# Six-bank PSUM ring for the first layer's column sums, with the edge-table set-up products moved into the remaining two banks

A Trainium2 kernel in raw Bass, reviewed for correctness before it was run.

## The reference

~~~python
import numpy as np
import jax
import jax.numpy as jnp
def _softmax(x, axis=-1):
    return jax.nn.softmax(x, axis=axis)
def _gelu(x):
    return jax.nn.gelu(x, approximate=True)
def _silu(x):
    return jax.nn.silu(x)
def _sigmoid(x):
    return jax.nn.sigmoid(x)
def _layernorm(x, axis=-1, eps=1e-05):
    m = jnp.mean(x, axis=axis, keepdims=True)
    v = jnp.var(x, axis=axis, keepdims=True)
    return (x - m) / jnp.sqrt(v + eps)
def _scatter_add(tgt, idx, src, axis=0):
    return tgt.at[idx].add(src)
def _segment_sum(src, seg, n):
    return jax.ops.segment_sum(src, seg, n)
kernel_name = 'mk_gnn_resnorm_d2_gnn_r8_ed14ac'
def setup_inputs(seed: int=0):
    np.random.seed(seed)
    _w = jnp.asarray
    def _rec_inputs():
        import jax
        import jax.numpy as jnp
        _gk = jax.random.key(seed)
        x = -0.0003713 + 1 * jax.random.normal(jax.random.fold_in(_gk, 1), (6250, 256), jnp.float32)
        _s = jax.random.randint(jax.random.fold_in(_gk, 2), (50000,), 0, 6250, jnp.int32)
        _d = jax.random.randint(jax.random.fold_in(_gk, 3), (50000,), 0, 6250, jnp.int32)
        _loop = jnp.arange(6250, dtype=jnp.int32)
        src = jnp.concatenate([_s, _d, _loop])
        dst = jnp.concatenate([_d, _s, _loop])
        _o = jnp.argsort(dst, stable=True)
        src = src[_o]
        dst = dst[_o]
        edge_type_8 = jax.random.randint(jax.random.fold_in(_gk, 12), (106250,), 0, 8, jnp.int32)
        return (x, src, dst, edge_type_8)
    x, src, dst, edge_type_8 = _rec_inputs()
    def _L0_gnn_setup():
        import jax, jax.numpy as jnp
        import numpy as np
        N_NODES = 6250
        N_EDGES = 100000
        D_IN = 256
        D_OUT = 256
        key = jax.random.key(seed)
        k1, k2, k3, k4 = jax.random.split(key, 4)
        bound = 1.0 / np.sqrt(D_IN)
        vertex_features = jax.random.normal(k1, (N_NODES, D_IN), dtype=jnp.float32)
        edge_index = jax.random.randint(k2, (2, N_EDGES), 0, N_NODES, dtype=jnp.int32)
        w0 = jax.random.uniform(k3, (D_IN, D_OUT), minval=-bound, maxval=bound, dtype=jnp.float32)
        w1 = jax.random.uniform(k4, (D_IN, D_OUT), minval=-bound, maxval=bound, dtype=jnp.float32)
        return {'vertex_features': vertex_features, 'edge_index': edge_index, 'w0': w0, 'w1': w1}
    _L0_gnn_all = _L0_gnn_setup()
    _L0_gnn_in = {k: v for k, v in _L0_gnn_all.items() if k in ('w0', 'w1')}
    del _L0_gnn_all
    def _L1_gnn_setup():
        import jax, jax.numpy as jnp
        import numpy as np
        N, E, R, H, D = (3750, 37500, 8, 8, 32)
        IN_F = 256
        NEG_SLOPE = 0.2
        key = jax.random.key(seed)
        k = jax.random.split(key, 6)
        x = jax.random.normal(k[0], (N, IN_F), dtype=jnp.float32)
        W = jax.random.normal(k[1], (R, H * D, IN_F), dtype=jnp.float32) * 0.05
        attn_src = jax.random.normal(k[2], (H, D), dtype=jnp.float32) * 0.1
        attn_dst = jax.random.normal(k[3], (H, D), dtype=jnp.float32) * 0.1
        edge_index = jax.random.randint(k[4], (2, E), 0, N, dtype=jnp.int64) if jax.config.read('jax_enable_x64') else jax.random.randint(k[4], (2, E), 0, N, dtype=jnp.int32)
        edge_type = jax.random.randint(k[5], (E,), 0, R, dtype=edge_index.dtype)
        return dict(x=x, W=W, attn_src=attn_src, attn_dst=attn_dst, edge_index=edge_index, edge_type=edge_type)
    _L1_gnn_all = _L1_gnn_setup()
    _L1_gnn_in = {k: v for k, v in _L1_gnn_all.items() if k in ('W', 'attn_src', 'attn_dst')}
    del _L1_gnn_all
    return {'x': x, 'src': src, 'dst': dst, 'edge_type_8': edge_type_8, 'L0_gnn_w0': _L0_gnn_in['w0'], 'L0_gnn_w1': _L0_gnn_in['w1'], 'L1_gnn_W': _L1_gnn_in['W'], 'L1_gnn_attn_src': _L1_gnn_in['attn_src'], 'L1_gnn_attn_dst': _L1_gnn_in['attn_dst']}
def reference(x, src, dst, edge_type_8, L0_gnn_w0, L0_gnn_w1, L1_gnn_W, L1_gnn_attn_src, L1_gnn_attn_dst):
    import jax
    import jax.numpy as jnp
    def _L0_gnn_ref(vertex_features, edge_index, w0, w1):
        import jax, jax.numpy as jnp
        import numpy as np
        N_NODES = 6250
        N_EDGES = 100000
        D_IN = 256
        D_OUT = 256
        w0_features = vertex_features @ w0
        w1_features = vertex_features @ w1
        dst, src = (edge_index[0], edge_index[1])
        messages = w1_features[src]
        neighbours = jax.ops.segment_sum(messages, dst, num_segments=vertex_features.shape[0])
        return jax.nn.relu(w0_features + neighbours)
    def _L1_gnn_ref(x, W, attn_src, attn_dst, edge_index, edge_type):
        import jax, jax.numpy as jnp
        import numpy as np
        N, E, R, H, D = (3750, 37500, 8, 8, 32)
        IN_F = 256
        NEG_SLOPE = 0.2
        n = x.shape[0]
        r = W.shape[0]
        h, d = attn_src.shape
        h_all = jnp.einsum('nf,rof->rno', x, W).reshape(r, n, h, d)
        src, dst = (edge_index[0], edge_index[1])
        h_src = h_all[edge_type, src]
        h_dst = h_all[edge_type, dst]
        scores = jnp.einsum('ehd,hd->eh', h_src, attn_src) + jnp.einsum('ehd,hd->eh', h_dst, attn_dst)
        scores = jnp.where(scores > 0, scores, NEG_SLOPE * scores)
        amax = jnp.maximum(jax.ops.segment_max(scores, dst, num_segments=n), 0.0)
        w = jnp.exp(scores - amax[dst])
        denom = jax.ops.segment_sum(w, dst, num_segments=n) + 1e-12
        w = w / denom[dst]
        msg = h_src * w[..., None]
        out = jax.ops.segment_sum(msg, dst, num_segments=n)
        return out.reshape(n, h * d)
    edge_index = jnp.stack([src, dst])
    x = _layernorm(x + _L0_gnn_ref(x, edge_index, L0_gnn_w0, L0_gnn_w1), axis=-1)
    x = _layernorm(x + _L1_gnn_ref(x, L1_gnn_W, L1_gnn_attn_src, L1_gnn_attn_dst, edge_index, edge_type_8), axis=-1)
    return x
_drawn_inputs = setup_inputs
def setup_inputs(seed=0):
    import zlib
    import numpy as np
    out = dict(_drawn_inputs(seed))
    spreads = {}
    factors = {}
    for name, (base, spread) in spreads.items():
        noise = np.random.default_rng([zlib.crc32(name.encode()), seed]).standard_normal(out[name].shape)
        drawn = base * np.exp(spread * noise) if base else spread * noise
        out[name] = jnp.asarray(drawn.astype(out[name].dtype))
    for name, factor in factors.items():
        out[name] = (out[name] * factor).astype(out[name].dtype)
    return out
~~~

## The kernel before

This version passed the check below.

Parts that the change does not touch are left out, as marked.

~~~python
from contextlib import ExitStack
import concourse.bass as bass
from concourse import mybir
P = 128
F32 = mybir.dt.float32
BF16 = mybir.dt.bfloat16
I32 = mybir.dt.int32
ALU = mybir.AluOpType
ACT = mybir.ActivationFunctionType
X = mybir.AxisListType.X
BIG = 1.0e30
NO_NODE = 8191.0
LN_EPS = 1e-5
DEN_EPS = 1e-12
SLOPE = 0.2
def graph_layers(nc, x, xT, src, dst, etype, w0, w1, W, WT, attn_src, attn_dst, out):
    N, D = x.shape
    E = src.shape[0]
    R = W.shape[0]
    H, HD = attn_src.shape
    DC = D // P
    NT = -(-N // P) + 1
    NT += NT % 2
    NP_ = NT * P
    ET = -(-E // P)
    TAIL = E - (ET - 1) * P
    B = P // H
    NB = -(-(ET + NT - 2) // B)
    STEPS = B * NB
    BLK = -(-STEPS // P)
    KP = BLK * P
    FULL = (ET - 1) // P
    REST = (ET - 1) - FULL * P
    RH = R * H
    AW = D + H
    KW = 2 * P + 2
    SLOTS = B + 1
    assert D == H * HD and B * H == P
    BK = NT // 2
    SPAN = 2 * P
    KR = BLK * P
    FULLR = E // KR
    PP = 4
    TB = PP * BLK
    NBT = -(-(-(-E // KR)) // PP)
    HC = P // 2
    WW = (TB * P + BK * (2 * HC - 2)) // HC
    COLS = -(-((E + BK * (P - 1)) // P) // 8) * 8
    NG = COLS // 4
    RING = 8
    OH = COLS // 2
    MASKED = 13
    assert WW <= P and COLS <= KR and OH <= 512 and E <= P * KR and NP_ * 512 < 2 ** 24
    def dram(name, shape, dt):
        return nc.dram_tensor(name, shape, dt, kind="Internal").ap()
    edge_rows_d = dram("edge_rows_d", [KP, 4 * P], F32)
    step_tile_d = dram("step_tile_d", [KP], I32)
    y_d = dram("y_d", [NP_, D], F32)
    ha_d = dram("ha_d", [NP_, R * AW], F32)
    x1_d = dram("x1_d", [NP_, D], F32)
    kl_d = dram("kl_d", [KP * H, KW], F32)
    feat_d = dram("feat_d", [3, KP * P], BF16)
    last_d = dram("last_d", [1 + KP], F32)
    first_d = dram("first_d", [KP + 1], F32)
    whole_d = dram("whole_d", [2, KP], F32)
    level_d = dram("level_d", [KP // B, 2 * H * SLOTS], F32)
    with ExitStack() as ctx:
        def sb(name, shape, dt):
            return ctx.enter_context(nc.sbuf_tensor(name, shape, dt))
        def sem(name):
            return ctx.enter_context(nc.semaphore(name))
        nodes = sb("nodes", [P, NT * AW], F32)
        RW = 25600
        region = sb("region", [P, RW], F32)
        ZW = 4864 + NT * RH
        edge_z = sb("edge_z", [P, ZW], F32)
        type_t = sb("type_t", [P, KP], F32)
        local_t = sb("local_t", [P, KP], F32)
        idx_t = sb("idx_t", [P, KP], I32)
        ident = sb("ident", [P, P], F32)
        iota_row = sb("iota_row", [P, P], F32)
        iota_n = sb("iota_n", [P, SPAN], F32)
# ... lines 83 to 87 left out
        iota8 = sb("iota8", [P, R], F32)
        tile_row = sb("tile_row", [1, KP], I32)
        bucket_row = sb("bucket_row", [1, KR], I32)
        wab = sb("wab", [P, DC, 2 * RH], F32)
        ps = ctx.enter_context(nc.psum_tensor("ps", [P, 8, 512], F32))
# ... lines 93 to 102 left out
        GA = 13312
# ... lines 104 to 276 left out
        ITN = NT // 2
        assert NT % 2 == 0
        SU = {}
        PS = {"wab": 1, "counts": 2, "v": 3, "wide": 3, "q": 8, "bucket": 9}
        IN = {"wab": 1, "v": 3, "wide": 7, "q": 9, "w_f": 10, "bucket": 12, "cells": 12}
# ... lines 282 to 307 left out
        AT = {"pads": 2, "rows": 12, "firsts": 16, "tiles": 20, "gather": 34, "local": 46, "turn": 50, "edges": 68,
              "square": 76, "borders": 92, "whole": 108, "links": 124}
        @block.vector
        def _(v):
# ... lines 312 to 416 left out
            def places_of(k):
                if k >= 3:
                    v.wait_ge(moved, k - 2)
                tiles = slice(TB * k, TB * k + TB)
                v.tensor_tensor(at[k % 3], iota_row[:, 0:HC].unsqueeze(1).to_broadcast([P, TB, HC]),
                                p_i[:, tiles].unsqueeze(2).to_broadcast([P, TB, HC]), ALU.is_equal).then_inc(at_made, 1)
            def windows_of(k):
                if k >= 4:
                    v.wait_ge(moved, k - 3)
                v.tensor_tensor(win[k % 4], iota_row[:, 0:WW].unsqueeze(1).to_broadcast([P, TB, WW]),
                                w_i[:, TB * k:TB * k + TB].unsqueeze(2).to_broadcast([P, TB, WW]),
                                ALU.is_equal).then_inc(win_v, 1)
            def halves_of(k):
                v.wait_ge(moved, k + 1)
                if k >= 2:
                    v.wait_ge(o_ps, k - 1)
                v.tensor_tensor(halves[k % 2][0:WW, :, :], ps[0:WW, 2 + k % 2, 0:HC].unsqueeze(1).to_broadcast([WW, 2, HC]),
                                sides[0:WW, :, k].unsqueeze(2).to_broadcast([WW, 2, HC]), ALU.mult).then_inc(halves_made, 1)
            for k in range(NBT):
                places_of(k)
# ... lines 437 to 440 left out
                if k == 1:
                    do(v.tensor_tensor(col_of, col_at.unsqueeze(1).to_broadcast([P, BLK, BK]),
                                       kf[:, 0:BLK].unsqueeze(2).to_broadcast([P, BLK, BK]), ALU.is_le))
                    do(v.tensor_reduce(b_f[:, 0:BLK], col_of, X, ALU.add))
                    do(v.tensor_scalar(b_f[:, 0:BLK], b_f[:, 0:BLK], -1.0, None, ALU.add))
                    SU["bucket"] = n[0]
            halves_of(NBT - 1)
            for h in range(2):
                v.wait_ge(sort_in, IN["cells"] + h + 1)
                v.tensor_scalar(y_idx[:, h * OH:(h + 1) * OH], cells_i[:, h * OH:(h + 1) * OH], 9, None,
                                ALU.logical_shift_right).then_inc(y_ready, 1)
            v.wait_ge(y_ready, 2)
            do(v.tensor_scalar(cells_i, cells_i, 511, None, ALU.bitwise_and))
            v.tensor_scalar(y_local, cells_i, -1.0, None, ALU.add).then_inc(y_ready, 1)
            def pad_rows():
                for a, pad in enumerate((int(NO_NODE), 0, 0)):
                    v.memset(rows_i[:, a, FULL, :], pad).then_inc(pads_set, 1)
            def edge_rows():
                v.wait_ge(edges_in, 16 * 13)
                for a in range(3):
                    last = v.tensor_copy(rows_f[:, :, a * P:(a + 1) * P], rows_i[:, a, :, :])
                do(last)
                do(v.scalar_tensor_tensor(out=rows_f[:, :, 3 * P:4 * P], in0=rows_f[:, :, P:2 * P], scalar=float(R),
                                          in1=rows_f[:, :, 2 * P:3 * P], op0=ALU.mult, op1=ALU.add))
                SU["rows"] = n[0]
                do(v.tensor_scalar(jfi[:, 0:BLK], rows_i[:, 0, :, 0], 7, None, ALU.logical_shift_right))
                do(v.tensor_copy(cf[:, 0:BLK], jfi[:, 0:BLK]))
                for b in range(BLK):
                    last = v.tensor_scalar(cf[:, b:b + 1], cf[:, b:b + 1], part[:, 0:1], float(P * b), ALU.add, ALU.add)
                do(last)
                SU["firsts"] = n[0]
            def step_tiles():
                v.wait_ge(firsts_made, 1)
                do(v.tensor_copy(firsts, ps[:, 4:6, :].rearrange("p a n -> p (a n)")[:, 0:KP]))
            def step_tiles_of(b):
                do(v.tensor_scalar(cmp[:, 1:ET], firsts[:, 1:ET], kf[:, b:b + 1], None, ALU.is_le))
                do(v.tensor_reduce(i_f[:, b:b + 1], cmp[:, 1:ET], X, ALU.add))
                if b == BLK - 1:
                    do(v.tensor_tensor(j_f[:, 0:BLK], kf[:, 0:BLK], i_f[:, 0:BLK], ALU.subtract))
                    do(v.tensor_scalar(j128[:, 0:BLK], j_f[:, 0:BLK], float(P), None, ALU.mult))
                    do(v.tensor_copy(i_i[:, 0:BLK], i_f[:, 0:BLK]))
                    do(v.tensor_copy(j_i[:, 0:BLK], j_f[:, 0:BLK]))
                    SU["tiles"] = n[0]
            def step_places():
                v.wait_ge(step_rows, 16 * BLK)
                for b in range(BLK):
                    last = v.tensor_scalar(step_local[:, b, :], step_f[:, b, 0:P], j128[:, b:b + 1], None, ALU.subtract)
                do(last)
                SU["local"] = n[0]
            def turned_places(b):
                v.wait_ge(tables_ps, b + 1)
                v.tensor_copy(local_t[:, b * P:b * P + P], ps[:, 6 + b % 2, 0:P]).then_inc(local_out, 1)
            def edge_features():
                v.wait_ge(rows_stored, 16)
                do(v.tensor_scalar(valid, step_local, 0.0, None, ALU.is_ge))
                do(v.scalar_tensor_tensor(out=valid, in0=step_local, scalar=float(P), in1=valid,
                                          op0=ALU.is_lt, op1=ALU.mult))
                do(v.scalar_tensor_tensor(out=dm[:, :, 1:P + 1], in0=step_f[:, :, 0:P], scalar=1.0, in1=valid,
                                          op0=ALU.add, op1=ALU.mult))
                do(v.memset(dm[:, :, 0:1], 0.0))
                SU["lasts"] = n[0]
                do(v.tensor_scalar(near, step_local, float(P), -1.0, ALU.min, ALU.max))
                do(v.tensor_tensor(square, near, near, ALU.mult))
                do(v.tensor_copy(feats[2], near))
            def square_digits():
                do(v.tensor_scalar(digit, square, 7, None, ALU.logical_shift_right))
                do(v.tensor_copy(feats[0], digit))
                do(v.tensor_scalar(digit, square, P - 1, None, ALU.bitwise_and))
                do(v.tensor_copy(feats[1], digit))
                SU["feats"] = n[0]
                ni, nd = square[:, 0, :], square[:, 1, :]
                nh, nf = near[:, 0, :], near[:, 1, :]
                c = near[:, 2, 0:4]
                do(v.tensor_tensor(ni, iota_row[:, :], iota_row[:, :], ALU.mult))
                do(v.tensor_scalar(c[:, 0:1], ident[:, 0:1], -2.0 * P, None, ALU.mult))
                do(v.scalar_tensor_tensor(out=c[:, 0:1], in0=ident[:, 1:2], scalar=-2.0, in1=c[:, 0:1],
                                          op0=ALU.mult, op1=ALU.add))
                do(v.tensor_tensor(c[:, 0:1], c[:, 0:1], ident[:, 4:5], ALU.add))
                do(v.tensor_scalar(c[:, 1:2], ident[:, 2:3], 4.0, None, ALU.mult))
                do(v.tensor_scalar(c[:, 2:3], ident[:, 3:4], -2.0 * P, None, ALU.mult))
                do(v.tensor_scalar(c[:, 3:4], ident[:, 4:5], -2.0, None, ALU.mult))
                do(v.tensor_scalar(nf, iota_row[:, :], c[:, 1:2], c[:, 0:1], ALU.mult, ALU.add))
                do(v.tensor_scalar(nd, ni, 7, None, ALU.logical_shift_right))
# ... lines 524 to 528 left out
            def borders():
                v.wait_ge(lasts_io, 16 * 3)
                keep, lead = kl_rows[:, :, 0:P], kl_rows[:, :, P + 2:KW]
                do(v.tensor_tensor(keep, dm[:, :, 1:P + 1], dm[:, :, 0:P], ALU.is_equal))
                do(v.tensor_tensor(lead, dm[:, :, 1:P + 1], dm[:, :, 0:1].to_broadcast([P, BLK, P]), ALU.is_equal))
                do(v.tensor_tensor(keep, keep, valid, ALU.mult))
                SU["firsts_kept"] = n[0]
# ... lines 536 to 543 left out
                for h in range(H):
                    last = v.tensor_scalar(pick[:, h * SLOTS:(h + 1) * SLOTS], iota_row[:, 0:SLOTS], float(h * SLOTS),
                                           pj[:, 2:3], ALU.add, ALU.is_equal)
                do(last)
            def whole_steps():
                v.wait_ge(firsts_io, 16 * 3)
                do(v.tensor_tensor(kl_rows[:, :, P + 1], kl_rows[:, :, KW - 1], kl_rows[:, :, P], ALU.mult))
                SU["kl"] = n[0]
            def link_rows():
                NBX = KP // B
                v.wait_ge(links_io, 16 * 4)
                v.memset(links_x, 0.0).then_inc(links_made, 1)
                v.wait_ge(links_made, 1)
                v.tensor_copy(links_x[0:NBX, 0, :, 1:SLOTS],
                              links_c[0:NBX, 0, :].unsqueeze(1).to_broadcast([NBX, H, B])).then_inc(links_made, 1)
                v.tensor_copy(links_x[0:NBX, 1, :, 0:B],
                              links_c[0:NBX, 1, :].unsqueeze(1).to_broadcast([NBX, H, B])).then_inc(links_made, 1)
            bucket_regs = [v.alloc_register(f"bucket{k}") for k in range(16)]
            v.wait_ge(sort_in, IN["bucket"])
            v.wait_ge(y_done, NT)
            def add_columns(g, bucket):
                for u in range(4):
                    k = 4 * g + u
                    v.wait_ge(segs0, k + 1)
                    if k:
                        v.wait_ge(added0, k)
                    into = sums0[:, ds(bucket[u] * (2 * D), 2 * D)]
                    v.tensor_tensor(into, ps[:, u, :], into, ALU.add).then_inc(added0, 1)
            for g in range(NG):
                if g % 4 == 0:
                    some = min(16, COLS - 4 * g)
                    v.load(bucket_regs[0:some], bucket_row[0:1, 4 * g:4 * g + some])
                    bucket = [v.snap(r, min_val=0, max_val=BK - 1) for r in bucket_regs[0:some]]
                add_columns(g, bucket[4 * (g % 4):4 * (g % 4) + 4])
                if g == AT["pads"]:
                    pad_rows()
                if g == AT["rows"]:
                    edge_rows()
                if g == AT["tiles"]:
                    step_tiles()
                if AT["tiles"] < g <= AT["tiles"] + BLK:
                    step_tiles_of(g - AT["tiles"] - 1)
                if g == AT["local"]:
                    step_places()
                if AT["turn"] < g <= AT["turn"] + 2 * BLK and (g - AT["turn"]) % 2 == 0:
                    turned_places((g - AT["turn"]) // 2 - 1)
                if g == AT["edges"]:
                    edge_features()
                if g == AT["square"]:
                    square_digits()
                if g == AT["borders"]:
                    borders()
                if g == AT["whole"]:
                    whole_steps()
                if g == AT["links"]:
                    link_rows()
                    SU["end"] = n[0]
            v.wait_ge(added0, COLS)
            v.sem_inc(xn_made, 4)
            for h in range(2):
# ... lines 604 to 647 left out
            def prepare(b, s, q):
                g = 4 * b + q
                if q == 0:
                    v.tensor_tensor(tmask[s % 2], type_t[:, ds(B * b, B)].unsqueeze(2).to_broadcast([P, B, R]),
                                    iota8[:, :].unsqueeze(1).to_broadcast([P, B, R]), ALU.is_equal).then_inc(mask_made, 1)
                    v.wait_ge(mask_made, b + 1)
                v.wait_ge(b_made, g + 3)
# ... lines 655 to 687 left out
            def batch(i, s, t):
# ... lines 689 to 769 left out
                if c:
                    v.wait_ge(factors, i + 1)
                    v.tensor_scalar(fm, factor, 1.0, ident[:, 0:1], ALU.subtract, ALU.mult).then_inc(fm_made, 1)
            in_batches(v, batch)
            add_sums(NB - 1, 3, read_tiles(v, tile_row, STEPS - 4, 4))
# ... lines 775 to 784 left out
            def residual_sums(it, par, turns):
# ... lines 786 to 792 left out
                v.tensor_tensor(x2.rearrange("p t (h d) -> p t h d", h=H),
                                two[:, :, 0:D].rearrange("p t (h d) -> p t h d", h=H),
                                den[:, 1, :, :].unsqueeze(3).to_broadcast([P, 2, H, HD]), ALU.mult).then_inc(res_made, 1)
                if not (isinstance(it, int) and it == 0):
                    finish(it - 1, 1 - par)
# ... lines 798 to 813 left out
        def _(sp):
# ... lines 815 to 864 left out
            sp.wait_ge(setup, SU["firsts_kept"])
            sp.dma_start(first_d[KP:KP + 1].rearrange("(a n) -> a n", a=1), dm[0:1, 0, 0:1]).then_inc(firsts_io, 16)
            sp.dma_start(first_d[0:KP].rearrange("(b p) -> p b", p=P), kl_rows[:, :, 0],
                         allow_slow_non_contiguous=True).then_inc(firsts_io, 16)
# ... lines 869 to 880 left out
            for n in range(2):
                sp.dma_start(links_c[0:KP // B, n, :], whole_d[n, :].rearrange("(b k) -> b k", k=B)).then_inc(links_io, 16)
            sp.wait_ge(links_made, 3)
            sp.dma_start(level_d.rearrange("b n -> b n"),
                         links_x[0:KP // B, :, :, :].rearrange("p a h k -> p (a h k)")).then_inc(links_io, 16)
            sp.wait_ge(links_io, 16 * 5)
            sp.wait_ge(setup, SU["end"])
# ... lines 888 to 939 left out
        def _(g):
# ... lines 941 to 964 left out
            def gather_step_rows():
                g.wait_ge(setup, SU["tiles"])
                g.wait_ge(rows_stored, 16)
                for b in range(BLK):
                    g.indirect_dma_start(step_f[:, b, :], None, edge_rows_d,
                                         bass.IndirectOffsetOnAxis(ap=i_i[:, b:b + 1], axis=0),
                                         bounds_check=KP - 1, oob_is_err=True).then_inc(step_rows, 16)
            for h in range(2):
                g.wait_ge(y_stored[h], 16 * ((ITN + 1 - h) // 2))
# ... lines 974 to 1004 left out
        def _(a):
# ... lines 1006 to 1017 left out
            for c in range(DC):
                a.copy(wab[:, c, 0:RH].rearrange("p (r h) -> p r h", r=R), wps[:, c, :, 0, :])
                last = a.copy(wab[:, c, RH:2 * RH].rearrange("p (h r) -> p r h", r=R), wps[:, c, :, 1, :])
            last.then_inc(sort_in, 1)
            def by_blocks(row):
                return row.rearrange("p (t b) -> p b t", b=BLK)
            a.wait_ge(sort_ps, PS["v"])
            for n, blocks in enumerate((slice(0, 4), slice(4, BLK))):
                a.copy(by_blocks(v_col)[:, blocks, :],
                       ps[:, 2 + n, 0:(blocks.stop - blocks.start) * P].rearrange("p (b t) -> p b t", t=P)).then_inc(sort_in, 1)
            for n in range(4):
                a.wait_ge(sort_ps, PS["wide"] + n + 1)
                a.copy(wide[:, 8 * n:8 * n + 8, :],
                       ps[:, 4 + n, 0:16 * BK].rearrange("p (k n) -> p k n", k=8)).then_inc(sort_in, 1)
            def keep_products(tile):
                par, h = tile // 2 % 2, tile % 2
                a.wait_ge(y_ps, tile + 1)
                if tile >= 4 and h == 0:
                    a.wait_ge(y_stored[par], 16 * ((tile // 2 - 2) // 2 + 1))
                a.copy(y_two[par][:, h, :], ps[:, tile % 2, 0:D]).then_inc(y_kept, 1)
                a.copy(sums0[:, tile * D:(tile + 1) * D], ps[:, tile % 2, D:2 * D]).then_inc(y_done, 1)
            for tile in range(NT):
                keep_products(tile)
            a.wait_ge(sort_ps, PS["q"])
            for n, blocks in enumerate((slice(0, 4), slice(4, BLK))):
                a.copy(by_blocks(q_i)[:, blocks, :],
                       ps[:, 6 + n, 0:(blocks.stop - blocks.start) * P].rearrange("p (b t) -> p b t", t=P)).then_inc(sort_in, 1)
            a.wait_ge(wp_made, 2)
            a.copy(w_f, w_i).then_inc(sort_in, 1)
            a.wait_ge(sort_in, IN["w_f"])
            def windows_of(k):
# ... lines 1049 to 1063 left out
            a.wait_ge(setup, SU["goes"])
            windows_of(0)
            for k in range(NBT):
                columns_of(k)
                if k % 4 == 1 and k + 3 < NBT:
                    windows_of(k + 3)
                if k == 2:
                    a.wait_ge(sort_ps, PS["bucket"])
                    a.copy(bucket_row[0:1, 0:512], ps[0:1, 0, :]).then_inc(sort_in, 1)
                    a.copy(bucket_row[0:1, 512:KR], ps[0:1, 1, 0:KR - 512]).then_inc(sort_in, 1)
            a.wait_ge(o_ps, NBT)
            for h in range(2):
                a.copy(cells_i[:, h * OH:(h + 1) * OH], ps[:, 4 + h, 0:OH]).then_inc(sort_in, 1)
            a.wait_ge(y_ready, 3)
            def column_one_hots(c):
                if c >= 4:
                    a.wait_ge(segs0, 4 * (c - 4) + 4)
                for u in range(4):
                    last = a.activation(sel0[c % 4][:, u, :], iota_n[:, :], ACT.Abs,
                                        bias=y_local[:, 4 * c + u:4 * c + u + 1], scale=-1.0)
                last.then_inc(sel0_near, 1)
                a.wait_ge(sel0_near, c + 1)
                a.activation(sel0[c % 4].rearrange("p u n -> p (u n)"), sel0[c % 4].rearrange("p u n -> p (u n)"), ACT.Relu,
                             bias=ones[:, 0:1], scale=-1.0).then_inc(sel0_made, 1)
            def turned_tables(b):
                a.wait_ge(tables_ps, b + 1)
                cols = slice(b * P, b * P + P)
                a.copy(type_t[:, cols], ps[:, 4 + b % 2, 0:P])
                a.copy(idx_t[:, cols], ps[:, 4 + b % 2, P:2 * P]).then_inc(tables_out, 1)
            for c in range(NG):
                column_one_hots(c)
                if AT["turn"] < c <= AT["turn"] + 2 * BLK and (c - AT["turn"]) % 2 == 0:
                    turned_tables((c - AT["turn"]) // 2 - 1)
            a.sem_inc(ab_copied, 1)
            a.sem_inc(h_copied, 4)
            a.sem_inc(xts_made, 1)
            for h in range(2):
                a.sem_inc(h_stored[h], 16)
            def copy_nodes(it, par):
                a.wait_ge(xt_ps, it + 3)
                a.copy(xts[par], ps[:, 2, :].rearrange("p (h c n) -> p h c n", h=2, c=DC)).then_inc(xts_made, 1)
            def copy_tables(it):
                for h in range(2):
                    tile = 2 * it + h
                    a.wait_ge(h_stored[h], 16 * (it + 1))
                    for q in range(4):
                        a.wait_ge(h_made, 4 * tile + q + 1)
                        a.copy(h_out[h][:, 2 * q:2 * q + 2, 0:D],
                               ps[:, 4 + q, :].rearrange("p (r n) -> p r n", r=2)).then_inc(h_copied, 1)
                    a.wait_ge(ab_ps, tile + 1)
                    a.copy(b_sb[:, ds(tile * RH, RH)], ps[:, 3, RH:2 * RH])
                    a.copy(h_out[h][:, :, D:AW],
                           ps[:, 3, 0:RH].rearrange("p (r n) -> p r n", r=R)).then_inc(ab_copied, 1)
                    a.wait_ge(h_copied, 4 * tile + 8)
                    a.wait_ge(ab_copied, tile + 2)
                    a.dma_start(ha_d[ds(tile * P, P), :], h_out[h].rearrange("p r w -> p (r w)")).then_inc(h_stored[h], 16)
# ... lines 1120 to 1134 left out
            def distances(b, q):
                for u in range(4):
                    last = a.activation(apart[q % 2][:, u, :], iota_row[:, :], ACT.Abs,
                                        bias=local_t[:, ds(B * b + 4 * q + u, 1)], scale=-1.0)
                last.then_inc(aparts, 1)
            def one_hots(b, q):
# ... lines 1141 to 1144 left out
            def batch(i, s, t):
# ... lines 1146 to 1153 left out
                if c:
                    a.wait_ge(turned, i + 1)
                    a.copy(s_row[h], ps[:, 7, 0:P]).then_inc(sloped, 1)
                if w:
                    distances(i - 1, 2)
# ... lines 1159 to 1162 left out
                if c:
                    a.wait_ge(lev_ps, i + 1)
                    both = ps[:, 7, 0:2 * P].rearrange("p (a k h) -> p a h k", a=2, h=H)
                    a.copy(lev[:, 0, :, 1:SLOTS], both[:, 0, :, :])
                    a.copy(lev[:, 1, :, 0:B], both[:, 1, :, :]).then_inc(lev_in, 1)
                if w:
                    distances(i - 1, 3)
# ... lines 1170 to 1178 left out
                if c:
# ... lines 1180 to 1183 left out
                    a.wait_ge(w_turned, i + 1)
                    a.copy(rows[s][:, :, D:AW], ps[:, 7, 0:P].rearrange("p (k h) -> p k h", k=B)).then_inc(w_ready, 1)
            in_batches(a, batch)
        @block.tensor
        def _(t):
            t.wait_ge(setup, SU["blk"])
            t.wait_ge(w_in, 48)
            for fc in range(DC):
                for r in range(R):
                    for c in range(DC):
                        mm = t.matmul(ps[:, 6, fc * 2 * RH + r * 2 * H:fc * 2 * RH + (r + 1) * 2 * H],
                                      lhsT=w_nat[:, r, c, fc * P:(fc + 1) * P], rhs=blk[:, c, :],
                                      start=(c == 0), stop=(c == DC - 1))
            mm.then_inc(sort_ps, 1)
            t.wait_ge(masked, MASKED)
            t.wait_ge(counted, BK - MASKED)
            for n, lhsT in enumerate((earlier, batch_first, batch_past, ones[:, 0:1].to_broadcast([P, P]))):
                mm = t.matmul(ps[:, 7, BK * n:BK * n + BK], lhsT=lhsT, rhs=cnt, start=True, stop=True)
            mm.then_inc(sort_ps, 1)
            def turn_rows(row, bank):
                for b in range(BLK):
                    mm = t.transpose(ps[:, bank + b // 4, (b % 4) * P:(b % 4) * P + P], row[:, b * P:b * P + P], ident[:, :])
                return mm
            t.wait_ge(v_made, 1)
            turn_rows(v_row, 2).then_inc(sort_ps, 1)
            t.wait_ge(setup, SU["wd"])
            t.wait_ge(sort_in, IN["wab"])
            for n in range(4):
                for k in range(8 * n, 8 * n + 8):
                    mm = t.matmul(ps[:, 4 + n, 2 * BK * (k - 8 * n):2 * BK * (k - 8 * n) + 2 * BK],
                                  lhsT=ident[:, PP * k:PP * k + 1].to_broadcast([P, P]),
                                  rhs=wd.rearrange("p a n -> p (a n)"), start=True, stop=True)
                mm.then_inc(sort_ps, 1)
            for tile in range(NT):
                it, h = tile // 2, tile % 2
# ... lines 1219 to 1222 left out
                for c in range(DC):
                    mm = t.matmul(ps[:, tile % 2, :], lhsT=x_t[it % 2][:, c, h * P:(h + 1) * P], rhs=w01[:, c, :],
                                  start=(c == 0), stop=(c == DC - 1))
                mm.then_inc(y_ps, 1)
            t.wait_ge(summed, BK)
            t.wait_ge(sort_in, IN["wide"])
            turn_rows(q_row, 6).then_inc(sort_ps, 1)
            def move(k):
# ... lines 1231 to 1236 left out
                for j in range(TB):
                    mm = t.matmul(ps[0:WW, 2 + k % 2, 0:HC], lhsT=win[k % 4][:, j, :], rhs=at[k % 3][:, j, :],
                                  start=(j == 0), stop=(j == TB - 1))
                mm.then_inc(moved, 1)
            def settle(k):
                t.wait_ge(halves_made, k + 1)
                t.wait_ge(s_made, k + 1)
                for h in range(2):
                    mm = t.matmul(ps[:, 4 + h, 0:OH], lhsT=halves[k % 2][0:WW, :, :].rearrange("p s n -> p (s n)"),
                                  rhs=S_c[k % 2][0:WW, h * OH:(h + 1) * OH], start=(k == 0), stop=(k == NBT - 1))
                mm.then_inc(o_ps, 1)
            for k in range(NBT):
                move(k)
                if k == 1:
                    t.wait_ge(setup, SU["bucket"])
                    t.wait_ge(y_done, NT)
                    for b in range(BLK):
                        mm = t.matmul(ps[0:1, b // 4, (b % 4) * P:(b % 4) * P + P], lhsT=b_f[:, b:b + 1], rhs=ident[:, :],
                                      start=True, stop=True)
                    mm.then_inc(sort_ps, 1)
                if k:
                    settle(k - 1)
            settle(NBT - 1)
            t.wait_ge(sort_in, IN["bucket"])
            def sum_columns(c):
                t.wait_ge(gath[c % 4][c % RING // 4], 64 * (c // RING + 1))
                t.wait_ge(sel0_made, c + 1)
                for u in range(4):
                    if c:
                        t.wait_ge(added0, 4 * (c - 1) + u + 1)
                    for h in range(2):
                        mm = t.matmul(ps[:, u, h * D:(h + 1) * D], lhsT=sel0[c % 4][:, u, h * P:(h + 1) * P],
                                      rhs=rows0[c % RING][:, u, :], start=True, stop=True)
                    mm.then_inc(segs0, 1)
            def first_edges():
                t.wait_ge(setup, SU["firsts"])
                for b in range(BLK):
                    mm = t.matmul(ps[:, 4 + b // 4, (b % 4) * P:(b % 4) * P + P], lhsT=cf[:, b:b + 1].to_broadcast([P, P]),
                                  rhs=ident[:, :], start=True, stop=True)
                mm.then_inc(firsts_made, 1)
            def turn_tables(b):
                t.wait_ge(setup, SU["local"])
                if b >= 2:
                    t.wait_ge(tables_out, b - 1)
                    t.wait_ge(local_out, b - 1)
                for n in range(2):
                    t.transpose(ps[:, 4 + b % 2, n * P:n * P + P], step_f[:, b, (n + 2) * P:(n + 3) * P], ident[:, :])
                t.transpose(ps[:, 6 + b % 2, 0:P], step_local[:, b, :], ident[:, :]).then_inc(tables_ps, 1)
            for c in range(NG):
                sum_columns(c)
                if c == AT["firsts"]:
                    first_edges()
                if AT["turn"] < c <= AT["turn"] + 2 * BLK and (c - AT["turn"]) % 2 == 1:
                    turn_tables((c - AT["turn"]) // 2)
            t.sem_inc(xt_ps, 2)
            t.wait_ge(wT_in, 16)
            t.wait_ge(tables_out, BLK)
            t.wait_ge(local_out, BLK)
            t.wait_ge(steps_stored, 32)
            t.wait_ge(added0, COLS)
            def turn_nodes(it, par):
                t.wait_ge(xn_made, 2 * it + 6)
                t.wait_ge(xts_made, it + 1)
                for h in range(2):
                    for c in range(DC):
                        mm = t.transpose(ps[:, 2, (h * DC + c) * P:(h * DC + c + 1) * P],
                                         xn[par][:, h, c * P:(c + 1) * P], ident[:, :])
                mm.then_inc(xt_ps, 1)
            def tables(it, par):
                t.wait_ge(xts_made, it + 2)
                for h in range(2):
                    tile = 2 * it + h
                    for q in range(4):
                        t.wait_ge(h_copied, 4 * tile + q + 1)
                        for c in range(DC):
                            mm = t.matmul(ps[:, 4 + q, :], lhsT=xts[par][:, h, c, :],
                                          rhs=wT_sb[:, c, 512 * q:512 * q + 512], start=(c == 0), stop=(c == DC - 1))
                        mm.then_inc(h_made, 1)
                    t.wait_ge(ab_copied, tile + 1)
                    for c in range(DC):
                        mm = t.matmul(ps[:, 3, 0:2 * RH], lhsT=xts[par][:, h, c, :], rhs=wab[:, c, :],
                                      start=(c == 0), stop=(c == DC - 1))
                    mm.then_inc(ab_ps, 1)
            def node_pair(it, par, turns):
                turn_nodes(it - 1, 1 - par)
# ... lines 1322 to 1341 left out
            def destination_scores(b, q, tile):
# ... lines 1343 to 1347 left out
                for u in range(4):
                    mm = t.matmul(ps[:, 5 + q % 2, RH * u:RH * u + RH], lhsT=st[q % 2][:, u, :],
                                  rhs=b_sb[:, ds(tile[4 * q + u] * RH, RH)], start=True, stop=True)
                mm.then_inc(b_made, 1)
            def sum_edges(b, s, q):
                t.wait_ge(msgs, 4 * b + q + 1)
# ... lines 1354 to 1358 left out
            def batch(i, s, t4):
# ... lines 1360 to 1373 left out
                if c:
                    t.wait_ge(zl_made, i + 1)
                    if w:
                        t.wait_ge(w_ready, i)
                    t.transpose(ps[:, 7, 0:P], z_c[h].rearrange("p k h -> p (k h)"), ident[:, :]).then_inc(turned, 1)
                if p:
                    destination_scores(i + 1, 0, tile)
                    node_rows(i + 1, nxt, t4n, 1)
                if c:
                    t.wait_ge(run_made, i + 1)
                    t.wait_ge(hm_made, i + 1)
                    for n, col in enumerate((run[:, P - 1:P], hm)):
                        mm = t.matmul(ps[:, 7, n * P:n * P + P], lhsT=col.to_broadcast([P, P]), rhs=ident[:, :],
                                      start=True, stop=True)
                    mm.then_inc(lev_ps, 1)
                for q in range(1, 4):
                    if w:
# ... lines 1391 to 1395 left out
                if c:
                    t.wait_ge(exps, i + 1)
                    t.transpose(ps[:, 7, 0:P], e_row, ident[:, :]).then_inc(w_turned, 1)
            in_batches(t, batch)
def kernel(x, src, dst, edge_type_8, L0_gnn_w0, L0_gnn_w1, L1_gnn_W, L1_gnn_attn_src, L1_gnn_attn_dst):
# ... lines 1401 to 1414 left out
    aps = {k: nc.dram_tensor(k + "_in", a.shape, mybir.dt.from_np(a.dtype), kind="ExternalInput").ap()
           for k, a in arrays.items()}
    out = nc.dram_tensor("out", (n, d), F32, kind="ExternalOutput").ap()
# ... lines 1418 to 1421 left out
~~~

## The change

The first layer's segment sums now rotate through six PSUM banks instead of four, so TensorE can run up to six columns ahead of VectorE's adds into `sums0`. `BANKS = 6` sets the rotation on both sides, and TensorE waits only for the column that last held the bank. The small set-up products that share this loop, the first-edge row and the turned step tables, move out of banks 4 and 5. They now use banks 6 and 7, with the three 128-column transposes of one block packed side by side in one bank.

~~~diff
--- before.py
+++ after.py
@@ -48,8 +48,9 @@
     COLS = -(-((E + BK * (P - 1)) // P) // 8) * 8
     NG = COLS // 4
     RING = 8
     OH = COLS // 2
+    BANKS = 6
     MASKED = 13
     assert WW <= P and COLS <= KR and OH <= 512 and E <= P * KR and NP_ * 512 < 2 ** 24
     def dram(name, shape, dt):
         return nc.dram_tensor(name, shape, dt, kind="Internal").ap()
@@ -470,9 +471,9 @@
                 do(last)
                 SU["firsts"] = n[0]
             def step_tiles():
                 v.wait_ge(firsts_made, 1)
-                do(v.tensor_copy(firsts, ps[:, 4:6, :].rearrange("p a n -> p (a n)")[:, 0:KP]))
+                do(v.tensor_copy(firsts, ps[:, 6:8, :].rearrange("p a n -> p (a n)")[:, 0:KP]))
             def step_tiles_of(b):
                 do(v.tensor_scalar(cmp[:, 1:ET], firsts[:, 1:ET], kf[:, b:b + 1], None, ALU.is_le))
                 do(v.tensor_reduce(i_f[:, b:b + 1], cmp[:, 1:ET], X, ALU.add))
                 if b == BLK - 1:
@@ -488,9 +489,9 @@
                 do(last)
                 SU["local"] = n[0]
             def turned_places(b):
                 v.wait_ge(tables_ps, b + 1)
-                v.tensor_copy(local_t[:, b * P:b * P + P], ps[:, 6 + b % 2, 0:P]).then_inc(local_out, 1)
+                v.tensor_copy(local_t[:, b * P:b * P + P], ps[:, 6 + b % 2, 2 * P:3 * P]).then_inc(local_out, 1)
             def edge_features():
                 v.wait_ge(rows_stored, 16)
                 do(v.tensor_scalar(valid, step_local, 0.0, None, ALU.is_ge))
                 do(v.scalar_tensor_tensor(out=valid, in0=step_local, scalar=float(P), in1=valid,
@@ -567,9 +568,9 @@
                     v.wait_ge(segs0, k + 1)
                     if k:
                         v.wait_ge(added0, k)
                     into = sums0[:, ds(bucket[u] * (2 * D), 2 * D)]
-                    v.tensor_tensor(into, ps[:, u, :], into, ALU.add).then_inc(added0, 1)
+                    v.tensor_tensor(into, ps[:, k % BANKS, :], into, ALU.add).then_inc(added0, 1)
             for g in range(NG):
                 if g % 4 == 0:
                     some = min(16, COLS - 4 * g)
                     v.load(bucket_regs[0:some], bucket_row[0:1, 4 * g:4 * g + some])
@@ -1087,10 +1088,10 @@
                              bias=ones[:, 0:1], scale=-1.0).then_inc(sel0_made, 1)
             def turned_tables(b):
                 a.wait_ge(tables_ps, b + 1)
                 cols = slice(b * P, b * P + P)
-                a.copy(type_t[:, cols], ps[:, 4 + b % 2, 0:P])
-                a.copy(idx_t[:, cols], ps[:, 4 + b % 2, P:2 * P]).then_inc(tables_out, 1)
+                a.copy(type_t[:, cols], ps[:, 6 + b % 2, 0:P])
+                a.copy(idx_t[:, cols], ps[:, 6 + b % 2, P:2 * P]).then_inc(tables_out, 1)
             for c in range(NG):
                 column_one_hots(c)
                 if AT["turn"] < c <= AT["turn"] + 2 * BLK and (c - AT["turn"]) % 2 == 0:
                     turned_tables((c - AT["turn"]) // 2 - 1)
@@ -1261,28 +1262,29 @@
             def sum_columns(c):
                 t.wait_ge(gath[c % 4][c % RING // 4], 64 * (c // RING + 1))
                 t.wait_ge(sel0_made, c + 1)
                 for u in range(4):
-                    if c:
-                        t.wait_ge(added0, 4 * (c - 1) + u + 1)
+                    k = 4 * c + u
+                    if k >= BANKS:
+                        t.wait_ge(added0, k - BANKS + 1)
                     for h in range(2):
-                        mm = t.matmul(ps[:, u, h * D:(h + 1) * D], lhsT=sel0[c % 4][:, u, h * P:(h + 1) * P],
+                        mm = t.matmul(ps[:, k % BANKS, h * D:(h + 1) * D], lhsT=sel0[c % 4][:, u, h * P:(h + 1) * P],
                                       rhs=rows0[c % RING][:, u, :], start=True, stop=True)
                     mm.then_inc(segs0, 1)
             def first_edges():
                 t.wait_ge(setup, SU["firsts"])
                 for b in range(BLK):
-                    mm = t.matmul(ps[:, 4 + b // 4, (b % 4) * P:(b % 4) * P + P], lhsT=cf[:, b:b + 1].to_broadcast([P, P]),
+                    mm = t.matmul(ps[:, 6 + b // 4, (b % 4) * P:(b % 4) * P + P], lhsT=cf[:, b:b + 1].to_broadcast([P, P]),
                                   rhs=ident[:, :], start=True, stop=True)
                 mm.then_inc(firsts_made, 1)
             def turn_tables(b):
                 t.wait_ge(setup, SU["local"])
                 if b >= 2:
                     t.wait_ge(tables_out, b - 1)
                     t.wait_ge(local_out, b - 1)
                 for n in range(2):
-                    t.transpose(ps[:, 4 + b % 2, n * P:n * P + P], step_f[:, b, (n + 2) * P:(n + 3) * P], ident[:, :])
-                t.transpose(ps[:, 6 + b % 2, 0:P], step_local[:, b, :], ident[:, :]).then_inc(tables_ps, 1)
+                    t.transpose(ps[:, 6 + b % 2, n * P:n * P + P], step_f[:, b, (n + 2) * P:(n + 3) * P], ident[:, :])
+                t.transpose(ps[:, 6 + b % 2, 2 * P:3 * P], step_local[:, b, :], ident[:, :]).then_inc(tables_ps, 1)
             for c in range(NG):
                 sum_columns(c)
                 if c == AT["firsts"]:
                     first_edges()
~~~

## The check

The check is the build for the chip, then a run in the instruction-level simulator with its race detector on. The run must end, and the outputs must be finite and agree with the reference within bounds. The ways it can end:

A. it passes
B. a data race: two accesses to the same memory (SBUF, PSUM or DRAM) that nothing orders, a PSUM bank conflict among them
C. a semaphore race: a wait that different increments can meet, or an increment or clear that is not ordered with a wait and can change what the wait sees
D. deadlock or hang: instructions wait on each other for ever, whether the build finds the cycle, the simulator stops, or the run times out
E. NaN or inf turns up in an output or on the way
F. wrong values: finite, but they differ from the reference by more than the check allows
G. a read of memory that was never written or still holds another tile's data, or an access out of bounds
H. the build refuses the kernel: no space, an operand or instruction that the hardware rules do not allow, or a check of the builder such as low-precision accumulation
I. the chip stops the program with an error

## The review, before the run

Sizes: NT = 50, ET = 831, STEPS = 880, BLK = 7, KP = 896, BK = 25, NBT = 30, COLS = 856, NG = 214.

**Ring of sums.** Column k = 4c+u goes to bank `k % BANKS`. VectorE waits `segs0 >= k + 1`, reads `ps[:, k % BANKS, :]` and raises `added0` to k+1. TensorE waits `added0 >= k - BANKS + 1`, which is the add of column k-6, the bank's last tenant. `segs0` rises once per column, after both halves. Column 6 needs `added0` 1 and column 855 needs 850. Safe.

**First use of banks 4 and 5 (columns 4 and 5).** Their last tenant is `settle`, which ACT reads into `cells_i`. TensorE's own `t.wait_ge(sort_in, IN["bucket"])` is only 12, while the cell copies make 13 and 14. The ordering comes by another path. VectorE waits for 13 and 14 before `y_ready` reaches 3, and ACT waits `y_ready >= 3` before any one-hot. TensorE waits `sel0_made >= c + 1`. Closed.

**Banks 6 and 7, earlier tenants.** `turn_rows(q_row, 6)` is read by ACT before `sort_in` reaches 12. Closed.

**First edges.** Seven 128-wide pieces fill bank 6 and 384 columns of bank 7. `ps[:, 6:8, :]` flattened to 0:896 reads exactly those. `firsts_made` orders the read. `turn_tables` later waits `SU["local"]`, which VectorE reaches after that copy. Safe.

**Turned tables, layout.** Types are at 0:128, indices at 128:256 and local places at 256:384. The readers' slices match, and 384 fits 512. Block b rewrites the bank of block b-2 only after `tables_out >= b - 1` and `local_out >= b - 1`. TensorE against each reader is ordered.

**Turned tables, the two readers against each other.** Before, ACT read bank 4+b%2 and VectorE read bank 6+b%2. Now ACT runs `a.copy(type_t[:, cols], ps[:, 6 + b % 2, 0:P])` and the `idx_t` copy. VectorE runs `v.tensor_copy(local_t..., ps[:, 6 + b % 2, 2 * P:3 * P])`. Both use the same bank and all 128 partitions, and both are released by the same `tables_ps >= b + 1`.

For b = 0, TensorE turns after column group 51, ACT copies after `column_one_hots(52)`, and VectorE copies after `add_columns(52)`. VectorE's position implies `segs0 >= 212`, hence `sel0_made >= 53`. That increment precedes ACT's copies in ACT's program.

ACT's completion is published by `tables_out`. TensorE first waits on it at b = 2, after group 55. The next one-hots, group 53, feed only a later add. VectorE never waits on `tables_out`, and ACT never waits on `local_out`. In general, VectorE's copy b is ordered after ACT's reads up to b-2 only. All seven blocks have the same hole.

The Trainium skill, page "PSUM — Partial Sum Buffer", counts ScalarE and VectorE reads of one bank and quadrant as a collision, even at disjoint columns. Disjoint columns therefore do not excuse it. ACT would usually finish first, since VectorE still has four columns to receive and add, but timing is not an ordering. A detector that works from semaphores should report it. One that ignores read against read, or looks only at actual overlap, would let it pass.

**Deadlock.** `first_edges` needs VectorE's group 12 and follows TensorE's group 16. `turn_tables(2)` needs VectorE's group 52 and follows TensorE's group 55. `sum_columns(55)` needs at most `added0` 218, which VectorE reaches in group 54 with `tables_ps` 2 already made at group 53. No cycle.

**Other buffers.** `sel0` still returns by `segs0`. The `rows0` wait on the `gath` semaphores is unchanged. The end of the loop still waits `tables_out`, `local_out` and `added0` in full before banks are used again.

**Numerics and build.** Each column is still a complete product with `start=True, stop=True`, added in the same order. No new shape or dtype appears.

Least trusted place: `turned_tables` and `turned_places` reading one bank with no wait between them. A repair would let VectorE wait `tables_out >= b + 1` before its copy.

Chances: A 27%, B 65%, C 1%, D 2%, E 0.5%, F 2%, G 1%, H 0.5%, I 1%.

Forecast: B.

## The result

The version failed with a data race.

~~~text
PsumBankConflict: PSUM bank conflict (core 0): DVE READ(ps) and the earlier Activation READ(ps) both use PSUM bank 6, partitions 0-31, and nothing orders them: the earlier instruction is Activation instruction #700 and engine DVE is only synchronized with Activation instructions through #698. Two engines may not access one 2048-byte PSUM bank within the same 32-partition quadrant at the same time, reads included and whether or not their bytes overlap (here partitions 0-127 on Activation and 0-127 on DVE): the bank is one single-ported RAM per partition and the hardware does not arbitrate. On trn2 the NEFF runs to completion and NRT reports TRAINIUM_NC_ERROR_TYPE_PSUM_COLLISION (NRT_EXEC_COMPLETED_WITH_ERR, code 1004), a colliding read can return corrupted data and a colliding Activation or DVE write is mostly dropped; measured for every pairing of a PE write, an Activation read or write and a DVE read or write in one block, clean across quadrants and across banks. Order the two with a semaphore wait, or put them on different banks. (neuron-cc's scheduler fences such pairs, in a pass concourse does not run; Tile serializes the accesses to each PSUM bank.)
Prior Instruction I-28100 : ACT TensorCopy out=[dt.int32@idx_t_set:[[896, 128], [1, 128]]] in=[dt.float32@ps_set+3200:[[4096, 128], [1, 128]]]  update:S[tables_out]++1
Current Instruction I-2963 : DVE TensorCopy wait:S[tables_ps]>=1 out=[dt.float32@local_t_set:[[896, 128], [1, 128]]] in=[dt.float32@ps_set+3328:[[4096, 128], [1, 128]]]  update:S[local_out]++1
~~~

## The repair

A later version passed the same check. Against the failing version:

~~~diff
--- before.py
+++ after.py
@@ -483,19 +483,19 @@
                     do(v.tensor_copy(j_i[:, 0:BLK], j_f[:, 0:BLK]))
                     SU["tiles"] = n[0]
             def step_places():
                 v.wait_ge(step_rows, 16 * BLK)
                 for b in range(BLK):
                     last = v.tensor_scalar(step_local[:, b, :], step_f[:, b, 0:P], j128[:, b:b + 1], None, ALU.subtract)
                 do(last)
                 SU["local"] = n[0]
             def turned_places(b):
-                v.wait_ge(tables_ps, b + 1)
+                v.wait_ge(tables_out, b + 1)
                 v.tensor_copy(local_t[:, b * P:b * P + P], ps[:, 6 + b % 2, 2 * P:3 * P]).then_inc(local_out, 1)
             def edge_features():
                 v.wait_ge(rows_stored, 16)
                 do(v.tensor_scalar(valid, step_local, 0.0, None, ALU.is_ge))
                 do(v.scalar_tensor_tensor(out=valid, in0=step_local, scalar=float(P), in1=valid,
                                           op0=ALU.is_lt, op1=ALU.mult))
                 do(v.scalar_tensor_tensor(out=dm[:, :, 1:P + 1], in0=step_f[:, :, 0:P], scalar=1.0, in1=valid,
                                           op0=ALU.add, op1=ALU.mult))
                 do(v.memset(dm[:, :, 0:1], 0.0))
~~~

## Why

The fault lies in two reads that the change brought into one PSUM bank. Before it, ScalarE read block b's tables from bank `4 + b % 2`, and VectorE read the turned local places from bank `6 + b % 2`. One semaphore, `tables_ps`, could release both readers, because they used different RAMs.

The change packs all three transposes of a block into bank `6 + b % 2`. ScalarE reads columns 0 to 255 of it in `turned_tables`, and VectorE reads columns 256 to 383 in `turned_places`. Both still begin with a wait on `tables_ps` at `b + 1`, and neither waits for the other.

The message fits block 0. The ScalarE source `ps_set+3200` is 6·512 + 128, that is bank 6 from column P, and its destination starts at the beginning of `idx_t`. So it is the second copy in `turned_tables(0)`. The VectorE source `ps_set+3328` is 6·512 + 256, its destination starts at the beginning of `local_t`, and it carries `wait:S[tables_ps]>=1`. So it is `turned_places(0)`.

With `AT["turn"]` at 50, TensorE makes block 0 after column group 51. ScalarE copies it after `column_one_hots(52)`, and VectorE copies it after `add_columns(52)`.

VectorE is not wholly unordered with ScalarE. The adds of group 52 wait for `segs0` at 212, and TensorE raises that only after `sel0_made` reaches 53, which the Relu of `column_one_hots(52)` raises. The two table copies follow that Relu in ScalarE's program.

The tool says VectorE is synchronized through #698 and the offending read is #700. Those numbers agree with the Relu, the `type_t` copy and the `idx_t` copy in turn, if the copies' waits are not instructions of their own. Only the `idx_t` copy is named by the tool.

The repair changes one line: `turned_places` now waits `v.wait_ge(tables_out, b + 1)`. `tables_out` rises once per block, on the `idx_t` copy, the later of ScalarE's two reads. ScalarE's queue is in order, so the wait covers the `type_t` copy as well.

Dropping the `tables_ps` wait loses nothing. ScalarE waits on `tables_ps` at `b + 1` before its copies, so TensorE's transposes are still ordered before VectorE's read.

The reverse direction was already closed. ScalarE's reads of block b+2 need TensorE's transposes of that block, and those wait for `local_out` at `b + 1`. The new wait adds no cycle: ScalarE's work for group 52 needs `segs0` at 196 and `tables_ps` at 1, both reached before VectorE gets there.

This is a cure, since a real semaphore now separates the reads. The six-bank ring, the move of the first-edge row and the packed layout stay as they were, and the repaired version passes, so none of them had to be undone.

The evidence does not settle whether blocks 1 to 6 would have been reported too. The code gives them the same hole. Nor does it show how close in time the two reads came, or what the extra wait costs.

## On a chip

It can do harm if the two reads overlap in time: the Trainium skill's page "PSUM — Partial Sum Buffer" records that ScalarE and VectorE reads of one bank and quadrant, at disjoint columns too, raise `PSUM_COLLISION` with status 1004 and can return wrong data, which here would be types, combined source-and-type indices or local places. Whether they overlap in this schedule is not shown, and no chip run of this kernel is shown.

## The review in hindsight

The review was right in letter and in cause. The deciding step was to take the readers of the moved banks against each other after clearing TensorE against each reader. It followed VectorE's knowledge of ScalarE through `segs0` and `sel0_made` to the Relu of group 52, and saw that the table copies come after that increment. It then refused to let disjoint columns or likely timing stand as an order. The repair is the one it proposed.

One statement is too weak. It says "VectorE's copy b is ordered after ACT's reads up to b-2 only". That counts only the path through TensorE's `tables_out` wait. The one-hot path it had just used gives more: VectorE's copy b follows the adds of group 52 + 2b, hence `sel0_made` at 53 + 2b. The Relu behind that count comes after `turned_tables(b - 1)` in ScalarE's program. So reads up to b-1 are ordered. Block b-1 lies in the other bank, so the conclusion about block b itself does not change.

Its 27% for a pass rested partly on a detector that might ignore read against read. The tool's message says reads are included.

## What to carry to other kernels

When results that lived in separate PSUM banks are packed into one bank, list every engine that reads them and check each pair of readers, not only writer against reader. Two reads by ScalarE and VectorE in one bank and quadrant need a semaphore between them, even at disjoint columns. A shared wait on the producer releases both readers and orders neither. An earlier increment by the other engine covers only the instructions up to that increment, not those that follow it in the same program.
